# A change to a kernel

A Trainium2 kernel in raw Bass. Each change is traced through the code before it is run; then its result is given, and at the end why.

## The inputs

The reference program's inputs, by name, type and shape:

~~~text
x: float32 [8, 256, 128]
ctx_1024: float32 [8, 1601, 128]
itok_BxSx64_0_2047: int32 [8, 256, 64]
L0_xattn_Wq: float32 [128, 128]
L0_xattn_bq: float32 [128]
L0_xattn_Wkv: float32 [128, 256]
L0_xattn_bkv: float32 [256]
L0_xattn_Wo: float32 [128, 128]
L0_xattn_bo: float32 [128]
L0_ffn_w1: float32 [8, 352, 128]
L0_ffn_w2: float32 [8, 128, 352]
L0_ffn_w3: float32 [8, 352, 128]
L0_ffn_new_w1: float32 [1, 352, 128]
L0_ffn_new_w2: float32 [1, 128, 352]
L0_ffn_new_w3: float32 [1, 352, 128]
L0_ffn_gate_weight: float32 [8, 128]
L0_ffn_new_gate_weight: float32 [1, 128]
L0_ffn_gate_bias: float32 [1]
L1_xattn_W_q: float32 [128, 128]
L1_xattn_W_kv_down: float32 [128, 128]
L1_xattn_W_kv_up: float32 [256, 128]
L1_xattn_W_out: float32 [128, 128]
L1_ffn_gate_w: float32 [8, 128]
L1_ffn_w_gate: float32 [8, 128, 176]
L1_ffn_w_up: float32 [8, 128, 176]
L1_ffn_w_down: float32 [8, 176, 128]
L1_ffn_sw_gate: float32 [128, 176]
L1_ffn_sw_up: float32 [128, 176]
L1_ffn_sw_down: float32 [176, 128]
L1_ffn_shared_gate_w: float32 [1, 128]
~~~

## The kernel

This version passes the check below. Parts that the changes do not touch are left out, as marked.

~~~python
import numpy as np
import concourse.bass as bass
from concourse import mybir
from contextlib import ExitStack
P = 128
NB, NQ, D = 8, 256, 128
NS = NQ // P
NK = 1601
NK1 = 256
NIDX = 64
H, HD = 16, 8
NP = H // 2
SLOT = 64
KC = (NK + P - 1) // P
KLAST = NK - (KC - 1) * P
KC1 = NK1 // P
V1 = HD + 1
QPART = (0, 1, 2, 0, 1, 0)
KPART = (0, 0, 0, 1, 1, 2)
NT = len(QPART)
KROWS = NT * HD
MROWS = KROWS + 3
SCALE = float(HD) ** -0.5
EPS = 1e-5
NE = 9
I0, I1 = 352, 176
F0, F1 = NE * I0, NE * I1
NC0 = (F0 + P - 1) // P
J0 = 3
TAIL = I1 - P
NT1 = (NE + 1) // 2
NEG = -1e30
NPS = 6
NHID = 10
NBANK = 7
QW, QG = 8, 4
QD = 32
TWO_ONES = float(np.array([1.0, 1.0], np.float32).view(np.uint16)[1::2].copy().view(np.float32)[0])
NM = 4
KM = (NK + NM - 1) // NM
MMAX = 512
def rows(c, total):
    return min(P, total - c * P)
def build(nc, x, ctx_in, itok, Wq, bq, Wkv, bkv, Wo, bo, w1, w2, w3, nw1, nw2, nw3, gw, ngw, gb,
          Wq1, Wd1, Wu1, Wout1, gw1, wg, wu, wd, swg, swu, swd, sgw, out):
    f32, bf16, i32, u32 = mybir.dt.float32, mybir.dt.bfloat16, mybir.dt.int32, mybir.dt.uint32
    ALU, ACT, AX = mybir.AluOpType, mybir.ActivationFunctionType, mybir.AxisListType.X
    k_parts = nc.dram_tensor("k_parts", [2, 3, P, NK], bf16, kind="Internal").ap()
    k1_parts = nc.dram_tensor("k1_parts", [3, P, NK1], bf16, kind="Internal").ap()
    with ExitStack() as es:
        def sb(name, shape, dt=f32):
            return es.enter_context(nc.sbuf_tensor(name, shape, dt))
        def psum(name, width):
            return es.enter_context(nc.psum_tensor(name, [P, width], f32))
        wq_sb, wkv_sb, wo_sb = sb("wq_sb", [P, D]), sb("wkv_sb", [P, 2 * D]), sb("wo_sb", [P, D])
        wq1T, wd1T, wu1T, wo1T = sb("wq1T", [P, D]), sb("wd1T", [P, D]), sb("wu1T", [P, 2 * D]), sb("wo1T", [P, D])
        bqs = sb("bqs", [P, D])
        bo_bc = sb("bo_bc", [P, D])
        bk_col, bv_col = sb("bk_col", [P, 1]), sb("bv_col", [P, 1])
        gb_bc = sb("gb_bc", [P, NE])
        gT = [sb("gT0", [P, NE]), sb("gT1", [P, NE])]
        w1T, w3T, w2T = sb("w1T", [P, F0]), sb("w3T", [P, F0]), sb("w2T", [P, NE * J0, D])
        wg_sb, wu_sb, wd_sb = (sb(n, [P, NE + NT1, P]) for n in ("wg_sb", "wu_sb", "wd_sb"))
        sq_nat = sb("sq_nat", [P, 5, P])
        ident, identb = sb("ident", [P, P]), sb("identb", [P, P], bf16)
        iota_f, iotab = sb("iota_f", [P, P]), sb("iotab", [P, P], bf16)
        comb = sb("comb", [P, 2 * V1])
        xs = [sb(f"x{k}", [P, NS, D]) for k in range(3)]
        xn = sb("xn", [P, NS, D])
        xnT = [sb("xnT0", [P, NQ]), sb("xnT1", [P, NQ])]
        stats, mv = sb("stats", [P, NS, 6]), sb("mv", [P, NS, 2])
        veps, rstd, neg_half = (sb(n, [P, NS, 1]) for n in ("veps", "rstd", "neg_half"))
        euler = sb("euler", [P, NS, NE])
        big = sb("big", [P, 7456])
        onehot = big[:, 0:1024].bitcast(bf16).rearrange("p (n q r) -> p n q r", q=QW, r=P)
        qst1 = big[:, 1024:2048].bitcast(bf16).rearrange("p (s h r) -> p s h r", s=NS, r=SLOT)
        qa1 = big[:, 2048:3072].bitcast(bf16).rearrange("p (a s q) -> p a s q", a=NP, s=NS)
        probs1 = big[:, 3072:5120].rearrange("p (n q) -> p n q", q=512)
# ... lines 79 to 114 left out
        cntT = [sb("cntT", [P, KC1, NQ]), sq_nat[:, 0:4, :].rearrange("p a b -> p (a b)").rearrange("p (c q) -> p c q", c=KC1)]
        maskT, maskq = sb("maskT", [P, KC1, NQ], bf16), sb("maskq", [P, NS, NK1], bf16)
# ... lines 117 to 125 left out
        def sem(name):
            return es.enter_context(nc.semaphore(name))
# ... lines 128 to 132 left out
        f_psum, f_read, m_psum, u_read = (sem(n) for n in ("f_psum", "f_read", "m_psum", "u_read"))
        nm_ready, m_ready, pv_done, oT_ready, at_ready = (sem(n) for n in ("nm_ready", "m_ready", "pv_done", "oT_ready", "at_ready"))
        m1_ready, mulp, at1_ready = (sem(n) for n in ("m1_ready", "mulp", "at1_ready"))
# ... lines 136 to 142 left out
        w_in, w2_in, w3_in, stage_psum, stage_dve, stage_act, const_ready, pre_dve, kst_one, pre_bv, pre_psum, pre_bo = (
            sem(n) for n in ("w_in", "w2_in", "w3_in", "stage_psum", "stage_dve", "stage_act", "const_ready", "pre_dve", "kst_one", "pre_bv", "pre_psum", "pre_bo"))
        class Steps:
            def __init__(self, eng, s):
                self.eng, self.s, self.n = eng, s, 0
            def do(self, ins):
                self.n += 1
                ins.then_inc(self.s, 1)
            def wait(self):
                self.eng.wait_ge(self.s, self.n)
            def link(self, ins):
                self.do(ins)
                self.wait()
# ... lines 156 to 175 left out
        PARTS = NS * NM
        NH0 = NP * PARTS
        NG = (KC + 1) // 2
        NGB = NP * NG
        O_AT, C_AT = 1, 2
        NCNT = P // QW
        def chunks(j):
            return range(2 * j, min(2 * j + 2, KC))
        chunk0 = [(0, e, j) for e in range(NE) for j in range(J0)]
        chunk1 = []
        for e in range(NE):
            if e % 2 == 0:
                chunk1.append((1, NE + e // 2, 0))
            chunk1.append((1, e, 0))
        CH = chunk0 + chunk1
        NCH = len(CH)
        def chunk_rows(u):
            l, e, j = CH[u]
            if l == 0:
                return min(P, I0 - j * P)
            return P if e < NE else (SLOT + TAIL if 2 * (e - NE) + 1 < NE else TAIL)
        def down_pieces(l, e):
            if l == 0:
                return [(chunk0.index((0, e, j)), 0, min(P, I0 - j * P), 2 * e + j if j < J0 - 1 else len(whole) + e) for j in range(J0)]
            o = SLOT * (e % 2)
            tail = NE + e // 2
            return [(len(chunk0) + chunk1.index((1, e, 0)), 0, P, e), (len(chunk0) + chunk1.index((1, tail, 0)), o, o + TAIL, tail)]
        def last_down(own):
            b, u = divmod(own, NCH)
            return "dn", b, max(e for e in range(2 * NE) if u in [piece[0] for piece in down_pieces(*divmod(e, NE))])
        F_NEED = {"s0": 1, "s1": 1, "ctx": 1, "key": 1, "val": 1, "lat": 1, "kv1": 1, "all0": 1, "all1": 1, "w1": 1}
        M_NEED = {"part": 2, "pair1": 2, "xT4": 1, "pq0": 1, "mq": 1, "aT0": 1, "o0": 1, "xT1": 1, "gate0": 1, "xT2": 1, "pq1": 1,
                  "aT1": 1, "o1": 1, "xT3": 1, "gate1": 1, "dn": 1, "q0": 1, "c0": 1, "cnt": 1, "q1": 1, "c1": 1}
        SERIAL = ("key", "n4a", "n1a", "n2a", "n3a", "le0", "le1")
        XL, CL = 56.0, 0.75
        EARLY = 32
        Y1 = XL - 1.0
        Y0 = Y1 + CL * len(chunk1)
        R = Y0 + CL * len(chunk0) + 1.6
        EARLY_STEP = (R - 2.4 - Y1 - 1.4) / (EARLY - 1)
        def order():
            at = []
            def put(t, kind, b, n=0):
                at.append((t, len(at), kind, b, n))
# ... lines 220 to 276 left out
        EV = order()
        fill, slot, rel, place, u_free, serial = {}, {}, {}, {}, {}, {}
# ... lines 279 to 293 left out
        at = {ev: k for k, ev in enumerate(EV)}
# ... lines 295 to 302 left out
            def since(k):
                return -1 if last[k] is None else given[last[k]]
# ... lines 305 to 317 left out
        def norm_no(kind, b):
            return count[kind + "a", b, 0]
        @block.sync
        def _(sp):
            def load_ctx(b):
                sp.dma_start(ctx_sb[:, 0:KC - 1, :],
                             ctx_in[b:b + 1, 0:(KC - 1) * P, :].rearrange("a (c p) d -> p (a c) d", p=P)).then_inc(ctx_in_s, 16)
                sp.dma_start(ctx_sb[0:KLAST, KC - 1, :],
                             ctx_in[b:b + 1, (KC - 1) * P:NK, :].rearrange("a k d -> (a k) d")).then_inc(ctx_in_s, 16)
# ... lines 327 to 338 left out
            for k, (a, b) in enumerate(((gw, ngw), (gw1, sgw))):
                sp.dma_start(gT_nat[k][0:8, :], a).then_inc(w_in, 16)
                sp.dma_start(gT_nat[k][8:9, :], b).then_inc(w_in, 16)
            sp.dma_start(wkv_sb[:, :], Wkv).then_inc(w2_in, 16)
            sp.dma_start(bk_col[:, :], bkv[0:D].rearrange("(p a) -> p a", a=1)).then_inc(w2_in, 16)
            sp.dma_start(bv_col[:, :], bkv[D:2 * D].rearrange("(p a) -> p a", a=1)).then_inc(w2_in, 16)
            sp.dma_start(bo_bc[:, :], bo.partition_broadcast(P)).then_inc(w2_in, 16)
            sp.dma_start(bqs[:, :], bq.partition_broadcast(P)).then_inc(w2_in, 16)
            sp.dma_start(gb_bc[:, 8:9], gb.partition_broadcast(P)).then_inc(w2_in, 16)
            sp.dma_start(wq_sb[:, :], Wq).then_inc(w2_in, 16)
            sp.dma_start(wo_sb[:, :], Wo).then_inc(w2_in, 16)
            def load_late():
                sp.wait_ge(pre_dve, 10)
                for dst, a, s in ((wg_sb, wg, swg), (wu_sb, wu, swu)):
                    sp.dma_start(dst[:, 0:8, :], a[:, :, 0:P].rearrange("e d i -> d e i")).then_inc(w3_in, 16)
                    sp.dma_start(dst[:, 8, :], s[:, 0:P]).then_inc(w3_in, 16)
                    for h in range(2):
                        sp.dma_start(dst[:, NE:NE + 4, SLOT * h:SLOT * h + TAIL],
                                     a.rearrange("(k h) d i -> h d k i", h=2)[h, :, :, P:I1]).then_inc(w3_in, 16)
                    sp.dma_start(dst[:, NE + 4, 0:TAIL], s[:, P:I1]).then_inc(w3_in, 16)
                sp.dma_start(wd_sb[:, 0:8, :], wd[:, 0:P, :].rearrange("e i d -> i e d")).then_inc(w3_in, 16)
                sp.dma_start(wd_sb[:, 8, :], swd[0:P, :]).then_inc(w3_in, 16)
                for h in range(2):
                    sp.dma_start(wd_sb[SLOT * h:SLOT * h + TAIL, NE:NE + 4, :],
                                 wd.rearrange("(k h) i d -> h i k d", h=2)[h, P:I1, :, :]).then_inc(w3_in, 16)
                sp.dma_start(wd_sb[0:TAIL, NE + 4, :], swd[P:I1, :]).then_inc(w3_in, 16)
            nkey = 0
            for kind, b, n in EV:
                if kind == "ldx":
                    if b >= 3:
                        sp.wait_ge(out_stored, 16 * (b - 2))
                    sp.dma_start(xs[b % 3][:, :, :], x[b:b + 1].rearrange("a (s p) d -> p (a s) d", p=P)).then_inc(x_in, 16)
                    if b >= 1:
                        sp.wait_ge(idxf_ready, b)
                    sp.dma_start(idx_i[:, :, :], itok[b:b + 1].rearrange("a (s p) k -> p (a s) k", p=P)).then_inc(idx_in, 16)
                elif kind == "ldc":
                    if b >= 1:
                        sp.wait_ge(f_psum, fill["ctx", b - 1, 3] + 1)
                    load_ctx(b)
                    if b == 0:
                        load_late()
                elif kind == "key":
# ... lines 381 to 391 left out
                    if n == 4:
                        sp.wait_ge(kw_done, 48 * nkey)
                        if b >= 1:
                            sp.wait_ge(f_psum, fill["s1", b - 1, NP - 1] + 1)
                        else:
                            sp.wait_ge(kst_one, 2)
                        for term in range(NT):
                            src = k1_parts[KPART[term]].rearrange("(a h d) k -> h d a k", h=2, d=HD)
                            for hh in range(2):
                                r = SLOT * hh + HD * term
                                sp.dma_start(k1st[r:r + HD, :, :], src[hh]).then_inc(k1st_in, 16)
                elif kind == "rel":
                    if n == 0:
# ... lines 405 to 407 left out
                    if b >= 1:
                        sp.wait_ge(f_psum, fill["s0", b - 1, NG * (2 * n + 2) - 1] + 1)
                    for term in range(NT):
                        src = k_parts[b % 2, KPART[term]].rearrange("(a h d) k -> h d a k", h=2, d=HD)
                        for hh in range(2):
                            r = SLOT * hh + HD * term
                            sp.dma_start(kst[r:r + HD, 2 * n:2 * n + 2, 0:NK], src[hh, :, 2 * n:2 * n + 2, :]).then_inc(kst_in[n], 16)
                elif kind == "out":
                    sp.wait_ge(out_ready, b + 1)
# ... lines 417 to 419 left out
        def _(pe):
            def keep_clock(n, bank=quarter[1]):
                for _ in range(n):
                    pe.matmul(bank, identb[:, :], identb[:, :].unsqueeze(1).to_broadcast([P, 4, P]), start=True, stop=True)
            def context_T(bank, g):
                for c in range(4 * g, min(4 * g + 4, KC)):
                    kn = rows(c, NK)
                    m = pe.transpose(bank[:, (c % 4) * P:(c % 4) * P + kn], ctx_sb[0:kn, c, :], ident[0:kn, 0:kn])
                return m
            def halves_T(bank, src):
                for s in range(NS):
                    m = pe.transpose(bank[:, s * P:(s + 1) * P], src(s), ident[:, :])
                return m
            def project(bank, src, w):
                for s in range(NS):
                    m = pe.matmul(bank[:, s * P:(s + 1) * P], src[:, s * P:(s + 1) * P], w, start=True, stop=True)
                return m
            def gate(bank, l):
                for s in range(NS):
                    m = pe.matmul(bank[:, s * NE:(s + 1) * NE], xnT[l][:, s * P:(s + 1) * P], gT[l][:, :], start=True, stop=True)
                return m
            def all_queries(bank, q, half):
                for k in range(8):
                    p, s = divmod(half * 8 + k, NS)
                    m = pe.transpose(bank[:, k * P:(k + 1) * P], q[:, s, 2 * p:2 * p + 2, :].rearrange("p h r -> p (h r)"), identb[:, :])
                return m
            def pair_queries(bank, q, p):
                for s in range(NS):
                    m = pe.transpose(bank[:, s * P:(s + 1) * P], q[:, s, 2 * p:2 * p + 2, :].rearrange("p h r -> p (h r)"), identb[:, :])
                return m
            def combine(bank, o):
                for s in range(NS):
                    m = pe.matmul(bank[:, s * 2 * V1:(s + 1) * 2 * V1], o[:, s * P:(s + 1) * P], comb[:, :], start=True, stop=True)
                return m
            def free_bank(ev):
                if f_free[ev] > 0:
                    pe.wait_ge(f_read, f_free[ev])
                if u_free[ev] > 0:
                    pe.wait_ge(u_read, u_free[ev])
                return quarter[place[ev][0]]
            def max_part(b, k):
# ... lines 461 to 464 left out
                if k % (4 * PARTS) == 0:
                    pe.wait_ge(f_read, fill["all0", b, p // 4] + 1)
                free_bank(("part", b, k))
                own = [quarter[q] for q in place["part", b, k]]
# ... lines 469 to 473 left out
            def scores(b, g):
# ... lines 475 to 481 left out
                for c in chunks(j):
                    kn = rows(c, NK)
                    for hh in range(2):
                        o = SLOT * hh
                        m = pe.matmul(own[hh][0:kn, (c % 2) * NQ:(c % 2 + 1) * NQ], kst[o:o + SLOT, p, c * P:c * P + kn],
                                      qp[o:o + SLOT, p % 2, :], start=True, stop=True)
                m.then_inc(f_psum, 1)
            def weigh(b, g):
                p, j = divmod(g, NG)
                pe.wait_ge(f_read, fill["s0", b, g] + 1)
                if j == 0 and NP * b + p >= 1:
                    pe.wait_ge(oT_ready, NP * b + p)
# ... lines 494 to 501 left out
            def max_pair(b, p):
                free_bank(("pair1", b, p))
                own = [quarter[q] for q in place["pair1", b, p]]
                if p == 0:
                    pe.wait_ge(k1st_in, 16 * 2 * NT * (b + 1))
                    pe.wait_ge(u_read, rel["mq", b, 0] + 1)
                pe.wait_ge(f_read, fill["all1", b, p // 4] + 1)
                for hh in range(2):
                    pe.matmul(own[hh], identb[:, :], maskq[:, :, :].rearrange("p s k -> p (s k)"), start=True, stop=False)
                for s in range(NS):
                    for hh in range(2):
                        o = SLOT * hh
                        m = pe.matmul(own[hh][:, s * NK1:(s + 1) * NK1], qa1[o:o + SLOT, p, s, :], k1st[o:o + SLOT, p, :],
                                      start=False, stop=(s == NS - 1))
                m.then_inc(m_psum, 1)
            def scores1(b, p):
                pe.wait_ge(u_read, rel["q1", b, p] + 1)
                free_bank(("s1", b, p))
                own = [quarter[k] for k in place["s1", b, p]]
                for hh in range(2):
                    pe.matmul(own[hh], identb[:, :], maskT[:, :, :].rearrange("p c q -> p (c q)"), start=True, stop=False)
                for c in range(KC1):
                    for hh in range(2):
                        o = SLOT * hh
                        m = pe.matmul(own[hh][:, c * NQ:(c + 1) * NQ], k1st[o:o + SLOT, p, c * P:(c + 1) * P], qp1[o:o + SLOT, p % 2, :],
                                      start=False, stop=(c == KC1 - 1))
                m.then_inc(f_psum, 1)
            def weigh1(b, p):
                bank = free_bank(("w1", b, p))
                pe.wait_ge(mulp, NP * b + p + 1)
                for c in range(KC1):
                    for hh in range(2):
                        q = QD * (2 * hh + c)
                        v = c * H * V1 + (2 * p + hh) * V1
                        m = pe.matmul(bank[q:q + QD, 0:NQ], v1_all[:, v:v + QD], probs1[:, (2 * p + hh) % 4, c * NQ:(c + 1) * NQ],
                                      start=True, stop=True, tile_position=(0, q))
                m.then_inc(f_psum, 1)
            def gate_up(b, u):
                l, e, j = CH[u]
# ... lines 541 to 546 left out
                if b == 0 and u == len(chunk0):
                    pe.wait_ge(w3_in, 16 * 15)
                wa, wb = ([w[:, e * I0 + j * P:e * I0 + j * P + n] for w in (w1T, w3T)] if l == 0 else [w[:, e, 0:n] for w in (wg_sb, wu_sb)])
                pe.matmul(g[0:n, 0:NQ], wa, xnT[l][:, :], start=True, stop=True)
                pe.matmul(g[0:n, NQ:2 * NQ], wb, xnT[l][:, :], start=True, stop=True).then_inc(gu_ready, 1)
            def down(b, e):
                l, own = divmod(e, NE)
                bank = free_bank(("dn", b, e))
                pieces = down_pieces(l, own)
                pe.wait_ge(u_read, rel["gu", b, max(u for u, _, _, _ in pieces)] + 1)
                w = (w2T, wd_sb)[l]
                for s in range(NS):
                    for k, (u, r0, r1, at) in enumerate(pieces):
                        m = pe.matmul(bank[:, s * P:(s + 1) * P], hid[r0:r1, (NCH * b + u) % NHID, s * P:(s + 1) * P], w[r0:r1, at, :],
                                      start=(k == 0), stop=(k == len(pieces) - 1))
                m.then_inc(m_psum, 1)
# ... lines 563 to 573 left out
            for k in range(2):
                pe.wait_ge((stage_dve, stage_act)[k], (len(stages) + 1 - k) // 2)
            pe.wait_ge(w2_in, 16 * 8)
            pe.wait_ge(pre_bv, 1)
            pe.matmul(quarter[1][:, 0:D], xn[:, 0, :], wo_sb[:, :], start=True, stop=True).then_inc(pre_psum, 1)
            pe.wait_ge(pre_bo, 1)
            for ev in EV:
# ... lines 581 to 591 left out
                elif kind == "ctx":
                    if n == 0:
                        pe.wait_ge(ctx_in_s, 32 * (b + 1))
                    context_T(free_bank(ev), n).then_inc(f_psum, 1)
                elif kind == "key" and n < 4:
                    bank = free_bank(ev)
                    pe.wait_ge(f_read, fill["ctx", b, n] + 1)
                    w = min(MMAX, NK - n * MMAX)
                    pe.matmul(bank[:, 0:w], wkv_sb[:, 0:D], ctxT[:, n * MMAX:n * MMAX + w], start=True, stop=True).then_inc(f_psum, 1)
                elif kind == "key":
                    bank = free_bank(ev)
                    pe.wait_ge(f_read, fill["lat", b, 0] + 1)
                    pe.matmul(bank[:, 0:NK1], wu1T[:, 0:D], cT[:, :], start=True, stop=True).then_inc(f_psum, 1)
                elif kind == "val":
                    bank = free_bank(ev)
                    pe.wait_ge(f_read, fill["ctx", b, n] + 1)
                    for c in range(4 * n, min(4 * n + 4, KC)):
                        kn = rows(c, NK)
                        m = pe.matmul(bank[0:kn, (c % 4) * P:(c % 4 + 1) * P], ctxT[:, c * P:c * P + kn], wkv_sb[:, D:2 * D], start=True, stop=True)
                    m.then_inc(f_psum, 1)
                elif kind == "lat":
                    bank = free_bank(ev)
                    pe.matmul(bank[:, 0:NK1], wd1T[:, :], ctxT[:, 0:NK1], start=True, stop=True).then_inc(f_psum, 1)
                elif kind == "kv1":
                    bank = free_bank(ev)
                    for c in range(KC1):
                        m = pe.matmul(bank[:, c * P:(c + 1) * P], cT[:, c * P:(c + 1) * P], wu1T[:, D:2 * D], start=True, stop=True)
                    m.then_inc(f_psum, 1)
                elif kind == "all0":
                    bank = free_bank(ev)
                    pe.wait_ge(qst_ready, b + 1)
                    all_queries(bank.bitcast(bf16), qst, n).then_inc(f_psum, 1)
                elif kind == "q0":
                    bank = free_bank(ev)
# ... lines 626 to 674 left out
                elif kind == "all1":
                    bank = free_bank(ev)
                    pe.wait_ge(qst1_ready, b + 1)
                    all_queries(bank.bitcast(bf16), qst1, n).then_inc(f_psum, 1)
                elif kind == "pair1":
                    max_pair(b, n)
# ... lines 681 to 688 left out
                elif kind == "c1":
                    bank = free_bank(ev)
                    pe.wait_ge(f_read, fill["w1", b, n] + 1)
                    combine(bank, oT1).then_inc(m_psum, 1)
                elif kind == "aT1":
# ... lines 694 to 703 left out
                    gate(bank, 1).then_inc(m_psum, 1)
        @block.scalar
        def _(act):
            def copy(o, i):
                return act.activation(o, i, ACT.Copy)
            for g, (dst, srcs) in enumerate(stages):
                if g % 2 == 1:
                    act.wait_ge(stage_psum, g + 1)
                    np_, w = dst.shape
                    copy(dst, quarter[g % 4][0:np_, 0:w]).then_inc(stage_act, 1)
            act.wait_ge(stage_psum, len(stages))
            act.wait_ge(w2_in, 16 * 8)
            act.wait_ge(pre_dve, 10)
            for ev in EV:
                kind, b, n = ev
                if kind in F_NEED:
                    e = fill[ev]
                    bank = quarter[place[ev][0]]
                    act.wait_ge(f_psum, e + 1)
                if kind == "s0":
                    p, j = divmod(n, NG)
                    kn, w = rows(2 * j, NK), NQ * len(chunks(j))
                    own = NGB * b + n
                    if own >= 3:
                        act.wait_ge(pv_done, own - 2)
                    own_banks = um[:, :].rearrange("p (h k) -> p h k", k=512)[0:kn, place[ev][0]:place[ev][-1] + 1, 0:w]
                    k = (2 * own) % NPS
                    act.activation(probs[0:kn, k:k + 2, 0:w], own_banks, ACT.Exp).then_inc(f_read, 1)
                elif kind == "gu":
                    own, nr = NCH * b + n, chunk_rows(n)
                    act.wait_ge(gu_ready, own + 1)
                    if own >= NHID:
                        act.wait_ge(m_psum, slot[last_down(own - NHID)] + 1)
                    act.activation(hid[0:nr, own % NHID, :], quarter[place[ev][0]][0:nr, 0:NQ], ACT.Silu).then_inc(th_ready, 1)
                elif kind == "ev0":
                    act.wait_ge(pv_done, NGB * b + NG * (n + 1))
                    if NP * b + n >= 1:
                        act.wait_ge(m_psum, slot["c0", b - (n == 0), (n - 1) % NP] + 1)
                    copy(oT[:, :], ob[:, 0:NQ]).then_inc(oT_ready, 1)
                elif kind == "ctx":
                    w = min(MMAX, NK - n * MMAX)
                    copy(ctxT[:, n * MMAX:n * MMAX + w], bank[:, 0:w]).then_inc(f_read, 1)
                elif kind == "key":
                    c = count[ev]
                    w = min(MMAX, NK - n * MMAX) if n < 4 else NK1
                    if c >= 2:
                        act.wait_ge(kp_ready, c - 1)
                        act.wait_ge(kw_done, 48 * (c - 1))
                    if n < 4:
                        act.activation(kf[:, 0:w], bank[:, 0:w], ACT.Identity, bias=bk_col[:, 0:1]).then_inc(kf_ready, 1)
                    else:
                        copy(kf[:, 0:w], bank[:, 0:w]).then_inc(kf_ready, 1)
                    act.wait_ge(kf_ready, c)
                    copy(kpart[0][:, 0:w], kf[:, 0:w]).then_inc(kp0_ready, 1)
                    act.wait_ge(kp0_ready, c).then_inc(f_read, 1)
                elif kind == "val":
                    nc_ = min(4, KC - 4 * n)
                    kn = rows(4 * n, NK)
                    copy(vaug[b % 2][0:kn, 4 * n:4 * n + nc_, :, 0:HD],
                         bank[0:kn, 0:nc_ * P].rearrange("p (c h d) -> p c h d", c=nc_, h=H)).then_inc(f_read, 1)
                elif kind == "lat":
                    copy(cT[:, :], bank[:, 0:NK1]).then_inc(f_read, 1)
                elif kind == "kv1":
                    copy(v1aug[:, :, :, 0:HD], bank[:, 0:NK1].rearrange("p (c h d) -> p c h d", c=KC1, h=H)).then_inc(f_read, 1)
                elif kind == "all0":
                    copy(qa[:, 4 * n:4 * n + 4, :, :].rearrange("p a s q -> p (a s q)"), bank.bitcast(bf16)).then_inc(f_read, 1)
                elif kind == "all1":
                    copy(qa1[:, 4 * n:4 * n + 4, :, :].rearrange("p a s q -> p (a s q)"), bank.bitcast(bf16)).then_inc(f_read, 1)
                elif kind == "s1":
                    if n >= 2:
                        act.wait_ge(f_psum, fill["w1", b, n - 2] + 1)
                    k = (2 * n) % 4
                    own_banks = um[:, :].rearrange("p (h k) -> p h k", k=512)[:, place[ev][0]:place[ev][-1] + 1, :]
                    act.activation(probs1[:, k:k + 2, :], own_banks, ACT.Exp).then_inc(f_read, 1)
                elif kind == "w1":
                    if NP * b + n >= 1:
                        act.wait_ge(m_psum, slot["c1", b - (n == 0), (n - 1) % NP] + 1)
                    copy(oT1, bank[:, 0:NQ]).then_inc(f_read, 1)
                elif kind == "le1":
                    act.wait_ge(lz_ready, count[ev])
                    act.activation(le[:, :, :], lz[:, :, :], ACT.Exp).then_inc(le_ready, 1)
        @block.vector
        def _(dve):
            def norm_stats(src, st):
                for s in range(NS):
                    st.do(dve.bn_stats(stats[:, s, :], src[:, s, :]))
                st.wait()
                for s in range(NS):
                    st.do(dve.bn_aggr(mv[:, s, :], stats[:, s, :]))
                st.wait()
                dve.tensor_scalar(veps[:, :, :], mv[:, :, 1:2], EPS, None, ALU.add).then_inc(mv_ready, 1)
            def norm_apply(n, src):
                dve.wait_ge(rstd_ready, n)
                for s in range(NS):
                    m = dve.tensor_scalar(xn[:, s, :], src[:, s, :], mv[:, s, 0:1], rstd[:, s, :], ALU.subtract, ALU.mult)
                m.then_inc(ln_ready, 1)
            def high_parts(q, st):
                st.link(dve.tensor_copy(q[:, :, :, 0:8], qs[:, :, :, :]))
                return dve.tensor_tensor(qres[:, :, :, :], qs[:, :, :, :], q[:, :, :, 0:8], ALU.subtract)
            def normalise(r, a, k, st):
                st.link(dve.reciprocal(k[:, :, :], r[:, :, :, HD]))
                return dve.tensor_tensor(a[:, :, :, :], r[:, :, :, 0:HD], k[:, :, :].unsqueeze(3).to_broadcast([P, NS, H, HD]), ALU.mult)
            def routing(l, b, st):
                dve.wait_ge(le_ready, count[f"le{l}", b, 0])
                if l == 0:
                    st.link(dve.tensor_scalar(lz[:, :, :], le[:, :, :], 1.0, None, ALU.add))
                    st.link(dve.reciprocal(ls[:, :, :], lz[:, :, :]))
                else:
                    st.link(dve.tensor_reduce(lsum[:, :], le[:, :, 0:8], AX, ALU.add))
                    st.link(dve.reciprocal(lrec[:, :], lsum[:, :]))
                    st.link(dve.tensor_tensor(ls[:, :, 0:8], le[:, :, 0:8], lrec[:, :].unsqueeze(2).to_broadcast([P, NS, 8]), ALU.mult))
                    st.do(dve.tensor_scalar(lz[:, :, 8:9], le[:, :, 8:9], 1.0, None, ALU.add))
                n = (NE, 8)[l]
                for s in range(NS):
                    st.do(dve.max(top[:, s, :], ls[:, s, 0:n]))
                st.wait()
                for s in range(NS):
                    st.do(dve.max_index(topi[:, s, :], top[:, s, :], ls[:, s, 0:n]))
                st.do(dve.scalar_tensor_tensor(out=wden[:, :], in0=top[:, :, 0], scalar=(1e-20, 0.0)[l], in1=top[:, :, 1],
                                               op0=ALU.add, op1=ALU.add))
                st.wait()
                st.do(dve.tensor_copy(topf[:, :, :], topi[:, :, 0:2]))
                st.link(dve.reciprocal(wrec[:, :], wden[:, :]))
                st.do(dve.scalar_tensor_tensor(out=wtop[:, :, :], in0=top[:, :, 0:2], scalar=1.0, in1=wrec[:, :].unsqueeze(2).to_broadcast([P, NS, 2]),
                                               op0=ALU.mult, op1=ALU.mult))
                st.link(dve.tensor_tensor(pick[:, :, :, 0:n].rearrange("p s t e -> p (s t) e"), iota_f[:, 0:n].unsqueeze(1).to_broadcast([P, 2 * NS, n]),
                                          topf[:, :, :].rearrange("p s t -> p (s t)").unsqueeze(2).to_broadcast([P, 2 * NS, n]), ALU.is_equal))
                st.link(dve.tensor_tensor(pick[:, :, :, 0:n].rearrange("p s t e -> p (s t) e"), pick[:, :, :, 0:n].rearrange("p s t e -> p (s t) e"),
                                          wtop[:, :, :].rearrange("p s t -> p (s t)").unsqueeze(2).to_broadcast([P, 2 * NS, n]), ALU.mult))
                if l == 1:
                    st.do(dve.reciprocal(cw[1][:, :, 8:9], lz[:, :, 8:9]))
                st.link(dve.tensor_tensor(cw[l][:, :, 0:n], pick[:, :, 0, 0:n], pick[:, :, 1, 0:n], ALU.add))
            def queries0(bank, b, st):
                if b >= 1:
                    dve.wait_ge(m_psum, slot["q0", b - 1, NP - 1] + 1)
                    dve.wait_ge(qst_ready, b)
                st.do(dve.memset(qst[:, :, :, KROWS:MROWS], 0.0))
                dve.scalar_tensor_tensor(out=qs[:, :, :, :].rearrange("p s h d -> p s (h d)"),
                                         in0=bank[:, 0:NQ].rearrange("p (s n) -> p s n", s=NS), scalar=SCALE,
                                         in1=bqs[:, :].unsqueeze(1).to_broadcast([P, NS, D]), op0=ALU.mult, op1=ALU.add).then_inc(u_read, 1)
                dve.wait_ge(u_read, rel["pq0", b, 0] + 1)
                st.wait()
                high_parts(qst, st).then_inc(qres_ready, 1)
            def gate_scores1(bank, st):
                g = bank[:, 0:NS * NE].rearrange("p (s e) -> p s e", s=NS)
                st.link(dve.tensor_reduce(lneg[:, :], g[:, :, 0:8], AX, ALU.max, negate=True))
                st.link(dve.tensor_scalar(lz[:, :, 8:9], g[:, :, 8:9], -1.0, None, ALU.mult))
                dve.tensor_tensor(lz[:, :, 0:8], g[:, :, 0:8], lneg[:, :].unsqueeze(2).to_broadcast([P, NS, 8]), ALU.add).then_inc(u_read, 1)
            st = Steps(dve, dve_step)
            dve.memset(gb_bc[:, 0:8], 0.0).then_inc(pre_dve, 1)
            for k in range(2):
                dve.memset(vaug[k][:, :, :, HD:V1], 1.0).then_inc(pre_dve, 1)
            dve.memset(v1_all[:, :], 1.0).then_inc(pre_dve, 1)
            dve.memset(qst[:, :, :, :], 0.0).then_inc(pre_dve, 1)
            dve.memset(neg_half[:, :, :], -0.5).then_inc(pre_dve, 1)
            dve.memset(euler[:, :, :], float(np.e)).then_inc(pre_dve, 1)
            dve.memset(ob[:, :], 0.0).then_inc(pre_dve, 1)
            dve.memset(wg_sb[:, NE:NE + NT1, :], 0.0).then_inc(pre_dve, 1)
            dve.memset(wu_sb[:, NE:NE + NT1, :], 0.0).then_inc(pre_dve, 1)
            for g, (dst, srcs) in enumerate(stages):
                if g % 2 == 0:
                    dve.wait_ge(stage_psum, g + 1)
                    np_, w = dst.shape
                    dve.tensor_copy(dst, quarter[g % 4][0:np_, 0:w]).then_inc(stage_dve, 1)
            dve.wait_ge(stage_psum, len(stages))
            dve.memset(kst[:, :, :].rearrange("p a k -> p (a k)").bitcast(f32), TWO_ONES).then_inc(kst_one, 1)
            dve.memset(k1st[:, :, :].rearrange("p a k -> p (a k)").bitcast(f32), TWO_ONES).then_inc(kst_one, 1)
            dve.wait_ge(w2_in, 16 * 8)
            dve.tensor_copy(xn[:, 0, :], bv_col[:, 0:1].to_broadcast([P, P])).then_inc(pre_bv, 1)
            st.do(dve.tensor_scalar(bqs[:, :], bqs[:, :], SCALE, None, ALU.mult))
            dve.wait_ge(pre_psum, 1)
            dve.tensor_tensor(bo_bc[:, :], quarter[1][:, 0:D], bo_bc[:, :], ALU.add).then_inc(pre_bo, 1)
            dve.wait_ge(pre_dve, 10)
            st.wait()
            for ev in EV:
                kind, b, n = ev
                X = xs[b % 3]
                if kind in M_NEED:
                    bank = quarter[place[ev][0]]
                    pair = um[:, :].rearrange("p (h k) -> p h k", k=512)[:, place[ev][0]:place[ev][-1] + 1, :]
                    dve.wait_ge(m_psum, slot[ev] + 1)
                if kind == "part":
                    u, j = divmod(n, NM)
                    p, s = divmod(u, NS)
                    own = NP * b + p
# ... lines 889 to 891 left out
                    dve.tensor_reduce(mx[:, p % 2, s, :, j], pair[:, :, 0:w], AX, ALU.max,
                                      negate=True).then_inc(u_read, 1)
                    if n % PARTS == PARTS - 1:
                        dve.wait_ge(u_read, rel[ev] + 1)
                        if own >= 2:
                            dve.wait_ge(m_ready, own - 1)
                        dve.tensor_reduce(nm[:, p % 2, :, :].rearrange("p s h -> p (s h)"), mx[:, p % 2, :, :, :].rearrange("p s h j -> p (s h) j"),
                                          AX, ALU.min).then_inc(nm_ready, 1)
                elif kind == "hd":
                    own, nr = NCH * b + n, chunk_rows(n)
                    g, h = quarter[place["gu", b, n][0]], hid[0:nr, own % NHID, :]
                    dve.wait_ge(th_ready, own + 1)
                    dve.tensor_tensor(h, h, g[0:nr, NQ:2 * NQ], ALU.mult).then_inc(u_read, 1)
                elif kind == "dn":
                    l, e = divmod(n, NE)
# ... lines 907 to 914 left out
                elif kind == "q0":
                    if NP * b + n >= 2:
                        dve.wait_ge(f_psum, fill["s0", b - (n < 2), NG * ((n - 2) % NP) + NG - 1] + 1)
                    dve.tensor_copy(qp[:, n % 2, :], bank.bitcast(bf16)[:, 0:NQ]).then_inc(u_read, 1)
                elif kind == "q1":
                    if NP * b + n >= 2:
                        dve.wait_ge(f_psum, fill["s1", b - (n < 2), (n - 2) % NP] + 1)
                    dve.tensor_copy(qp1[:, n % 2, :], bank.bitcast(bf16)[:, 0:NQ]).then_inc(u_read, 1)
                elif kind in ("c0", "c1"):
# ... lines 924 to 928 left out
                elif kind == "cnt":
                    dve.tensor_copy(cntT[b % 2].rearrange("p c (s q) -> p q s c", s=NS)[:, QW * n:QW * (n + 1), :, :],
                                    bank[:, 0:QW * NS * KC1].rearrange("p (q s c) -> p q s c", s=NS, c=KC1)).then_inc(u_read, 1)
                elif kind == "eq":
                    dve.wait_ge(onediff_ready, NCNT * b + n + 1)
# ... lines 934 to 969 left out
                elif kind == "gate0":
                    g = bank[:, 0:NS * NE].rearrange("p (s e) -> p s e", s=NS)
                    dve.tensor_tensor(ls[:, :, :], g, gb_bc[:, :].unsqueeze(1).to_broadcast([P, NS, NE]), ALU.add).then_inc(u_read, 1)
                    dve.wait_ge(u_read, rel[ev] + 1)
                    dve.tensor_scalar(lz[:, :, :], ls[:, :, :], -1.0, None, ALU.mult).then_inc(lz_ready, 1)
                elif kind == "gate1":
                    gate_scores1(bank, st)
                    dve.wait_ge(u_read, rel[ev] + 1).then_inc(lz_ready, 1)
                elif kind == "rt0":
                    routing(0, b, st)
                elif kind == "rt1":
                    routing(1, b, st)
                elif kind == "msk":
                    dve.wait_ge(u_read, rel["cnt", b, NCNT - 1] + 1)
                    if b >= 1:
                        dve.wait_ge(f_psum, fill["s1", b - 1, NP - 1] + 1)
                    dve.tensor_scalar(maskT[:, :, :], cntT[b % 2][:, :, :], 0.0, NEG, ALU.is_equal, ALU.mult).then_inc(mask_ready, 1)
                elif kind == "mq":
                    dve.tensor_copy(maskq[:, :, :].rearrange("p s k -> p (s k)"), bank.bitcast(bf16)[:, 0:NS * NK1]).then_inc(u_read, 1)
                elif kind == "pq1":
                    st.do(dve.memset(qst1[:, :, :, KROWS:SLOT], 0.0))
                    dve.tensor_scalar(qs[:, :, :, :], bank[:, 0:NQ].rearrange("p (s h d) -> p s h d", s=NS, h=H), SCALE, None,
                                      ALU.mult).then_inc(u_read, 1)
                    dve.wait_ge(u_read, rel[ev] + 1)
                    st.wait()
                    high_parts(qst1, st).then_inc(qres1_ready, 1)
                elif kind == "pair1":
                    dve.tensor_reduce(mx1[:, n, :, :], pair.rearrange("p h (s k) -> p h s k", k=NK1),
                                      AX, ALU.max, negate=True).then_inc(u_read, 1)
        @block.gpsimd
        def _(pool):
            def rstd_of(n):
                pool.wait_ge(mv_ready, n)
                pool.tensor_tensor(rstd[:, :, :], veps[:, :, :], neg_half[:, :, :], ALU.pow).then_inc(rstd_ready, 1)
            def next_indices(b, st):
                pool.wait_ge(idxt_ready, b + 1)
                if b >= 1:
                    pool.wait_ge(m_psum, slot["cnt", b - 1, NCNT - 1] + 1)
                st.link(pool.tensor_scalar(idx_hi[:, :], idx_t[:, :], float(P), None, ALU.is_ge))
# ... lines 1009 to 1016 left out
            def low_parts(q, res_ready, ready, n, st):
                pool.wait_ge(res_ready, n)
                st.link(pool.tensor_copy(q[:, :, :, 8:16], qres[:, :, :, :]))
                st.link(pool.tensor_tensor(q[:, :, :, 16:24], qres[:, :, :, :], q[:, :, :, 8:16], ALU.subtract))
                st.link(pool.tensor_copy(q[:, :, :, 24:40], q[:, :, :, 0:16]))
                pool.tensor_copy(q[:, :, :, 40:48], q[:, :, :, 0:8]).then_inc(ready, 1)
            def max_parts(q, src, p, ready, n, st):
                def col(t):
                    return q[:, :, 2 * p:2 * p + 2, KROWS + t]
                st.link(pool.tensor_copy(col(0), src))
                st.link(pool.tensor_tensor(nmr[:, :, :], src, col(0), ALU.subtract))
                st.link(pool.tensor_copy(col(1), nmr[:, :, :]))
                pool.tensor_tensor(col(2), nmr[:, :, :], col(1), ALU.subtract).then_inc(ready, 1)
                pool.wait_ge(ready, n)
# ... lines 1031 to 1034 left out
            st.wait()
            pool.affine_select(out=ident[:, :], in_=ident[:, :], compare_op=ALU.not_equal, fill=1.0, base=0,
                               pattern=[[-1, P]], channel_multiplier=1).then_inc(const_ready, 1)
            pool.affine_select(out=identb[:, :], in_=identb[:, :], compare_op=ALU.not_equal, fill=1.0, base=0,
                               pattern=[[-1, P]], channel_multiplier=1).then_inc(const_ready, 1)
            st.do(pool.tensor_copy(iota_f[:, :], iota_i[:, :]))
            st.do(pool.tensor_copy(iotab[:, :], iota_i[:, :]))
            st.do(pool.memset(idx_c[:, :, :], 0.0))
            st.link(pool.memset(comb[:, :], 0.0))
            for t in range(4):
                part = comb[QD * t:QD * (t + 1), V1 * (t // 2):V1 * (t // 2 + 1)]
                st.link(pool.affine_select(out=part, in_=part, compare_op=ALU.not_equal, fill=1.0, base=0,
                                           pattern=[[-1, V1]], channel_multiplier=1))
            pool.wait_ge(pre_dve, 10)
            pool.wait_ge(stage_psum, len(stages))
            for ev in EV:
                kind, b, n = ev
                X = xs[b % 3]
                if kind == "part" and n % PARTS == PARTS - 1:
                    p = n // PARTS
                    pool.wait_ge(nm_ready, NP * b + p + 1)
                    max_parts(qst, nm[:, p % 2, :, :], p, m_ready, NP * b + p + 1, st)
                elif kind == "df":
                    own, q = divmod(QG * n, QW)
                    if q == 0 and NCNT * b + own >= 2:
                        prev = NCNT * b + own - 2
# ... lines 1061 to 1070 left out
                elif kind == "xT4":
                    if b == 0:
                        pool.wait_ge(pre_bo, 1)
                    pool.wait_ge(ln_ready, norm_no("n4", b))
                    pool.tensor_tensor(X[:, :, :], X[:, :, :], bo_bc[:, :].unsqueeze(1).to_broadcast([P, NS, D]), ALU.add).then_inc(xb_ready, 1)
                elif kind == "idx":
                    next_indices(b, st)
# ... lines 1078 to 1081 left out
                elif kind == "key":
                    c = count[ev]
                    w = min(MMAX, NK - n * MMAX) if n < 4 else NK1
                    pool.wait_ge(kp0_ready, c)
                    pool.tensor_tensor(kf[:, 0:w], kf[:, 0:w], kpart[0][:, 0:w], ALU.subtract).then_inc(kres_ready, 1)
                    pool.wait_ge(kres_ready, c)
                    pool.tensor_copy(kpart[1][:, 0:w], kf[:, 0:w]).then_inc(kp1_ready, 1)
                    pool.wait_ge(kp1_ready, c)
                    pool.tensor_tensor(kpart[2][:, 0:w], kf[:, 0:w], kpart[1][:, 0:w], ALU.subtract).then_inc(kp_ready, 1)
                elif kind == "pair1":
                    pool.wait_ge(u_read, rel[ev] + 1)
                    max_parts(qst1, mx1[:, n, :, :].rearrange("p h s -> p s h"), n, m1_ready, NP * b + n + 1, st)
                elif kind == "mu":
                    k = (2 * n) % 4
                    pool.wait_ge(f_read, fill["s1", b, n] + 1)
                    pool.tensor_tensor(probs1[:, k:k + 2, :], probs1[:, k:k + 2, :],
                                       cntT[b % 2].rearrange("p c q -> p (c q)").unsqueeze(1).to_broadcast([P, 2, 512]), ALU.mult).then_inc(mulp, 1)
                elif kind == "le0":
                    pool.wait_ge(lz_ready, count[ev])
                    pool.tensor_tensor(le[:, :, :], euler[:, :, :], lz[:, :, :], ALU.pow).then_inc(le_ready, 1)
_INS = ['x', 'ctx_1024', 'itok_BxSx64_0_2047', 'L0_xattn_Wq', 'L0_xattn_bq', 'L0_xattn_Wkv', 'L0_xattn_bkv', 'L0_xattn_Wo',
        'L0_xattn_bo', 'L0_ffn_w1', 'L0_ffn_w2', 'L0_ffn_w3', 'L0_ffn_new_w1', 'L0_ffn_new_w2', 'L0_ffn_new_w3',
        'L0_ffn_gate_weight', 'L0_ffn_new_gate_weight', 'L0_ffn_gate_bias', 'L1_xattn_W_q', 'L1_xattn_W_kv_down',
        'L1_xattn_W_kv_up', 'L1_xattn_W_out', 'L1_ffn_gate_w', 'L1_ffn_w_gate', 'L1_ffn_w_up', 'L1_ffn_w_down',
        'L1_ffn_sw_gate', 'L1_ffn_sw_up', 'L1_ffn_sw_down', 'L1_ffn_shared_gate_w']
def kernel(**inputs):
    import numpy as _np
    import concourse.bacc as _bacc
    from concourse.bass_utils import run_bass_kernel_spmd as _run
    nc = _bacc.Bacc("TRN2", target_bir_lowering=False, num_devices=1)
    arrays, args = {}, []
    for name in _INS:
        a = _np.ascontiguousarray(inputs[name])
        arrays[f"in_{name}"] = a
        args.append(nc.dram_tensor(f"in_{name}", a.shape, mybir.dt.from_np(a.dtype), kind="ExternalInput").ap())
    args.append(nc.dram_tensor("out_0", (NB, NQ, D), mybir.dt.float32, kind="ExternalOutput").ap())
# ... lines 1118 to 1121 left out
~~~

## The check

Each version is built for the chip and then run in the instruction-level simulator with its race detector on. The run must end, and the outputs must be finite and agree with the reference within bounds. A version can fail by a data race, a semaphore race, a deadlock, NaN or inf, wrong values, a read of memory that it has not written, or a refusal by the build. The simulator fills memory that was never written with NaN and refuses most reads of bytes that still belong to an earlier tile.

## Change 1, to the kernel above

~~~diff
--- before.py
+++ after.py
@@ -29,9 +29,9 @@
 J0 = 3
 TAIL = I1 - P
 NT1 = (NE + 1) // 2
-NEG = -1e30
+NEG, BIG = -1e30, 3e38
 NPS = 6
-NHID = 10
+NHID = 8
 NBANK = 7
 QW, QG = 8, 4
 QD = 32
@@ -60,7 +60,7 @@
         gb_bc = sb("gb_bc", [P, NE])
         gT = [sb("gT0", [P, NE]), sb("gT1", [P, NE])]
         w1T, w3T, w2T = sb("w1T", [P, F0]), sb("w3T", [P, F0]), sb("w2T", [P, NE * J0, D])
-        wg_sb, wu_sb, wd_sb = (sb(n, [P, NE + NT1, P]) for n in ("wg_sb", "wu_sb", "wd_sb"))
+        wg_sb, wu_sb, wd_sb = (sb(n, [P, NE + k, P]) for n, k in (("wg_sb", NT1), ("wu_sb", NT1), ("wd_sb", NE)))
         sq_nat = sb("sq_nat", [P, 5, P])
         ident, identb = sb("ident", [P, P]), sb("identb", [P, P], bf16)
         iota_f, iotab = sb("iota_f", [P, P]), sb("iotab", [P, P], bf16)
@@ -193,13 +193,11 @@
             l, e, j = CH[u]
             if l == 0:
                 return min(P, I0 - j * P)
-            return P if e < NE else (SLOT + TAIL if 2 * (e - NE) + 1 < NE else TAIL)
+            return P
         def down_pieces(l, e):
             if l == 0:
                 return [(chunk0.index((0, e, j)), 0, min(P, I0 - j * P), 2 * e + j if j < J0 - 1 else len(whole) + e) for j in range(J0)]
-            o = SLOT * (e % 2)
-            tail = NE + e // 2
-            return [(len(chunk0) + chunk1.index((1, e, 0)), 0, P, e), (len(chunk0) + chunk1.index((1, tail, 0)), o, o + TAIL, tail)]
+            return [(len(chunk0) + chunk1.index((1, k, 0)), 0, P, at) for k, at in ((e, e), (NE + e // 2, NE + e))]
         def last_down(own):
             b, u = divmod(own, NCH)
             return "dn", b, max(e for e in range(2 * NE) if u in [piece[0] for piece in down_pieces(*divmod(e, NE))])
@@ -348,7 +346,7 @@
             sp.dma_start(wq_sb[:, :], Wq).then_inc(w2_in, 16)
             sp.dma_start(wo_sb[:, :], Wo).then_inc(w2_in, 16)
             def load_late():
-                sp.wait_ge(pre_dve, 10)
+                sp.wait_ge(pre_dve, 11)
                 for dst, a, s in ((wg_sb, wg, swg), (wu_sb, wu, swu)):
                     sp.dma_start(dst[:, 0:8, :], a[:, :, 0:P].rearrange("e d i -> d e i")).then_inc(w3_in, 16)
                     sp.dma_start(dst[:, 8, :], s[:, 0:P]).then_inc(w3_in, 16)
@@ -359,9 +357,9 @@
                 sp.dma_start(wd_sb[:, 0:8, :], wd[:, 0:P, :].rearrange("e i d -> i e d")).then_inc(w3_in, 16)
                 sp.dma_start(wd_sb[:, 8, :], swd[0:P, :]).then_inc(w3_in, 16)
                 for h in range(2):
-                    sp.dma_start(wd_sb[SLOT * h:SLOT * h + TAIL, NE:NE + 4, :],
+                    sp.dma_start(wd_sb[SLOT * h:SLOT * h + TAIL, NE:NE + 8, :].rearrange("p (k h) d -> p k h d", h=2)[:, :, h, :],
                                  wd.rearrange("(k h) i d -> h i k d", h=2)[h, P:I1, :, :]).then_inc(w3_in, 16)
-                sp.dma_start(wd_sb[0:TAIL, NE + 4, :], swd[P:I1, :]).then_inc(w3_in, 16)
+                sp.dma_start(wd_sb[0:TAIL, 2 * NE - 1, :], swd[P:I1, :]).then_inc(w3_in, 16)
             nkey = 0
             for kind, b, n in EV:
                 if kind == "ldx":
@@ -518,13 +516,11 @@
                 pe.wait_ge(u_read, rel["q1", b, p] + 1)
                 free_bank(("s1", b, p))
                 own = [quarter[k] for k in place["s1", b, p]]
-                for hh in range(2):
-                    pe.matmul(own[hh], identb[:, :], maskT[:, :, :].rearrange("p c q -> p (c q)"), start=True, stop=False)
                 for c in range(KC1):
                     for hh in range(2):
                         o = SLOT * hh
                         m = pe.matmul(own[hh][:, c * NQ:(c + 1) * NQ], k1st[o:o + SLOT, p, c * P:(c + 1) * P], qp1[o:o + SLOT, p % 2, :],
-                                      start=False, stop=(c == KC1 - 1))
+                                      start=True, stop=True)
                 m.then_inc(f_psum, 1)
             def weigh1(b, p):
                 bank = free_bank(("w1", b, p))
@@ -713,7 +709,7 @@
                     copy(dst, quarter[g % 4][0:np_, 0:w]).then_inc(stage_act, 1)
             act.wait_ge(stage_psum, len(stages))
             act.wait_ge(w2_in, 16 * 8)
-            act.wait_ge(pre_dve, 10)
+            act.wait_ge(pre_dve, 11)
             for ev in EV:
                 kind, b, n = ev
                 if kind in F_NEED:
@@ -860,6 +856,7 @@
             dve.memset(ob[:, :], 0.0).then_inc(pre_dve, 1)
             dve.memset(wg_sb[:, NE:NE + NT1, :], 0.0).then_inc(pre_dve, 1)
             dve.memset(wu_sb[:, NE:NE + NT1, :], 0.0).then_inc(pre_dve, 1)
+            dve.memset(wd_sb[:, NE:2 * NE, :], 0.0).then_inc(pre_dve, 1)
             for g, (dst, srcs) in enumerate(stages):
                 if g % 2 == 0:
                     dve.wait_ge(stage_psum, g + 1)
@@ -873,7 +870,7 @@
             st.do(dve.tensor_scalar(bqs[:, :], bqs[:, :], SCALE, None, ALU.mult))
             dve.wait_ge(pre_psum, 1)
             dve.tensor_tensor(bo_bc[:, :], quarter[1][:, 0:D], bo_bc[:, :], ALU.add).then_inc(pre_bo, 1)
-            dve.wait_ge(pre_dve, 10)
+            dve.wait_ge(pre_dve, 11)
             st.wait()
             for ev in EV:
                 kind, b, n = ev
@@ -981,8 +978,6 @@
                     routing(1, b, st)
                 elif kind == "msk":
                     dve.wait_ge(u_read, rel["cnt", b, NCNT - 1] + 1)
-                    if b >= 1:
-                        dve.wait_ge(f_psum, fill["s1", b - 1, NP - 1] + 1)
                     dve.tensor_scalar(maskT[:, :, :], cntT[b % 2][:, :, :], 0.0, NEG, ALU.is_equal, ALU.mult).then_inc(mask_ready, 1)
                 elif kind == "mq":
                     dve.tensor_copy(maskq[:, :, :].rearrange("p s k -> p (s k)"), bank.bitcast(bf16)[:, 0:NS * NK1]).then_inc(u_read, 1)
@@ -1045,7 +1040,7 @@
                 part = comb[QD * t:QD * (t + 1), V1 * (t // 2):V1 * (t // 2 + 1)]
                 st.link(pool.affine_select(out=part, in_=part, compare_op=ALU.not_equal, fill=1.0, base=0,
                                            pattern=[[-1, V1]], channel_multiplier=1))
-            pool.wait_ge(pre_dve, 10)
+            pool.wait_ge(pre_dve, 11)
             pool.wait_ge(stage_psum, len(stages))
             for ev in EV:
                 kind, b, n = ev
@@ -1094,8 +1089,9 @@
                 elif kind == "mu":
                     k = (2 * n) % 4
                     pool.wait_ge(f_read, fill["s1", b, n] + 1)
-                    pool.tensor_tensor(probs1[:, k:k + 2, :], probs1[:, k:k + 2, :],
-                                       cntT[b % 2].rearrange("p c q -> p (c q)").unsqueeze(1).to_broadcast([P, 2, 512]), ALU.mult).then_inc(mulp, 1)
+                    pool.scalar_tensor_tensor(out=probs1[:, k:k + 2, :], in0=probs1[:, k:k + 2, :], scalar=BIG,
+                                              in1=cntT[b % 2].rearrange("p c q -> p (c q)").unsqueeze(1).to_broadcast([P, 2, 512]),
+                                              op0=ALU.min, op1=ALU.mult).then_inc(mulp, 1)
                 elif kind == "le0":
                     pool.wait_ge(lz_ready, count[ev])
                     pool.tensor_tensor(le[:, :, :], euler[:, :, :], lz[:, :, :], ALU.pow).then_inc(le_ready, 1)
~~~

### Trace

1. Hunks in diff order.
 - Constants: `BIG = 3e38` is new; `NHID` goes 10 to 8 (the `hid` ring).
 - `wd_sb` grows from 14 to 18 slots of [128,128]; `wg_sb` and `wu_sb` keep 14.
 - `chunk_rows` gives 128 for every layer-1 chunk.
 - `down_pieces` for layer 1 uses 128 rows for the tail, with weight slot `NE + e`.
 - SP, ACT, DVE and Pool wait for `pre_dve` 11; DVE gains an 11th memset, on `wd_sb`.
 - `load_late` spreads the tail rows of `wd` over slots 9 to 17.
 - `scores1` loses its mask matmuls, and its products become `start=True, stop=True`.
 - `msk` loses its wait on `f_psum`.
 - `mu` becomes a Pool `scalar_tensor_tensor`, min then mult.

2. Space. `wd_sb` grows by 4 * 128 * 4 = 2048 bytes per partition. The declaration of `hid` is left out. It is a matmul operand next to fp32 weights, so two slots fewer of 256 fp32 would free 2 * 1024 = 2048 bytes. The total cannot be formed from the printed lines, and no net growth is visible.

3. Count of `pre_dve`. The increments are gb_bc 1, vaug 3, v1_all 4, qst 5, neg_half 6, euler 7, ob 8, wg 9, wu 10, wd 11. All come from DVE, and every printed wait asks for 11, so the count is met exactly. The DMAs into `wd_sb` follow `sp.wait_ge(pre_dve, 11)`, so the memset and the loads are ordered.

4. Tail weights. For h=0, `wd_sb[0:48, 9:17]` split as (k h) and indexed h=0 names slots 9, 11, 13, 15, which are experts 0, 2, 4, 6. For h=1, rows 64:112 go to slots 10, 12, 14, 16, which are experts 1, 3, 5, 7. Both sides have shape [48, 4, 128]. The shared expert 8 lands in slot 2*9-1 = 17 = NE+8, rows 0:48. This matches `NE + e` for e=0, 5, 8. The load count stays 5+5+5 = 15, matching `pe.wait_ge(w3_in, 16 * 15)`, which precedes the first layer-1 gate_up and therefore every layer-1 down on PE.

5. Does the 128-row tail product read garbage? Slots 9 to 13 of `wg_sb` and `wu_sb` are zeroed over all 128 columns. The loads fill columns 0:48 and 64:112 (only 0:48 for slot 13). With n=128, gate and up rows outside those are 0, so `Silu` gives 0 and the `hd` product 0. ACT writes `hid[0:nr]` with nr=128, and DVE multiplies the same rows. The two printed matmuls use `g[0:n...]`; the line setting n in gate_up is left out. For expert 0 the tail hid holds expert 1 in rows 64:112, finite, and slot 9 has zero there from the memset. For expert 1 the roles swap. The extra terms are exact zeros, and every byte read has a writer.

6. Ring of 8. `gu` waits for `last_down(own - NHID)`. In layer 0, chunk 8 reuses the slot of chunk 0, last read by dn 0, which needs chunks 0 to 2; dn 0 may trail chunk 2 by up to five chunks. In layer 1 the order is T0=27, e0=28, e1=29, T1=30, ..., T4=39, e8=40. T0 is last read by e1's down, which needs chunk 29; its slot is next used by own 35, six chunks after 29. T1=30 is last read by e3's down, needing chunk 32; reuse is at 38, again six. At the end, T4=39 and e8=40 are read by the down of e=8 and reused six or seven chunks into the next batch's sequence.
 Can ACT then block a PE event that stands ahead of the needed down? The event placement is in `order`, left out. The chunk spacing is `CL = 0.75`, so six chunks are 4.5 time units, while the printed margins around the chunk runs are 1.4 to 2.4 units. That suggests downs follow within a few chunks, but it does not prove it. The reuse stays data-safe because the wait is computed from the new pieces; only a stall could come of it. This remains a modest deadlock risk.

7. `scores1` without masks. Banks `own[0]` and `own[1]` each receive c=0 in columns 0:256 and c=1 in 256:512. The Trainium skill (PSUM page) states that a starting matmul clears the written bits of the whole bank on the quadrants, not the data. Nothing accumulates afterwards, so the c=0 columns survive c=1's start. Rows 0:64 and 64:128 are different row tiles, and that page warns against two row tiles in one bank; here hh=0 and hh=1 write different banks, so it closes. Every column is written.

8. Are unselected keys still excluded? The exponent is score minus the maximum over selected keys, since `max_pair` still adds `maskq`. A selected key gives at most about 1. An unselected one may exceed 1, even overflow to inf in `probs1`. Then `min(inf, 3e38) * 0 = 0`, because `cntT` is 0 exactly where the mask was. 3e38 is below the largest fp32 (about 3.4e38), so the scalar is finite. Without the min, inf * 0 would be NaN; the min comes first as `op0`. The results equal the former ones, where exp(-1e30) was 0. A simulator objection to inf itself would need a gap above about 88, which normalised activations make unlikely.

9. Operand rules of the new Pool instruction. Output, in0 and in1 are fp32 in SBUF, [128, 2, 512], with a stride-0 middle dimension for in1 as before; no PSUM operand. DVE issues the same instruction form in this kernel with a broadcast in1. The Trainium skill does not say whether Pool takes this opcode, so a small build risk stays. Its waits on `f_read` and its increment of `mulp` are unchanged, each core works on its own partitions, and the in-place pattern is identical.

10. The removed `msk` wait. It guarded `maskT` against the mask matmuls of the previous batch's `scores1`, now gone. Who else reads `maskT`? The `mq` bank is copied into `maskq`, so its PE side, left out, should transpose `maskT`. DVE's own `mq` event of b-1 runs `dve.wait_ge(m_psum, slot[ev] + 1)`, a PE completion, before `msk` of b, provided EV holds them in that order. In the passing version `msk` of b waited on s1(b-1, 7), which needs DVE's q1(b-1, 7) and, through the maximum parts, DVE's pair1(b-1, 7) and so mq(b-1). Those had to stand earlier in DVE's stream or the old kernel would have hung. No printed line makes that event order depend on the mask wait.

11. Transitive use of that wait. `maskq` is rewritten by mq(b) after DVE has waited on m_psum for pair1(b-1, 7), by the same order. `qp1` keeps its own s1 wait in `q1`. `cntT[b % 2]` is read later by Pool `mu`; an s1 completion precedes the corresponding `mu`, so the removed wait never protected that read. The order for it comes from mulp, weigh1, c1 and DVE's c1 wait. Nothing is left uncovered in the printed lines.

12. Weighing. No certain fault was found. The riskiest new access is the full-height tail product; `dve.memset(wd_sb[:, NE:2 * NE, :], 0.0)` with the wait for 11 closes it. The remaining possibilities, in order, are a stall from the shorter ring under the unseen event order, then a refusal of the Pool instruction. The forecast is a pass.

Verdict before the run: it passes the check (chance of passing: 82 in 100).

### Result

The version was refused by the build.

~~~text
ValueError: I-22811: Engine Pool is invalid for TensorScalarPtr instruction. Must be DVE. A scalar_tensor_tensor runs only on the Vector engine (DVE), and the compiler refuses the program. Use nc.vector.scalar_tensor_tensor
  line 1114, in kernel: build(nc, *args)
  line 994, in build: @block.gpsimd
  line 1092, in _: pool.scalar_tensor_tensor(out=probs1[:, k:k + 2, :], in0=probs1[:, k:k + 2, :], scalar=BIG,
~~~

## Trying a fix

Step 9 left open whether Pool takes this opcode, and I-22811 settles it: `scalar_tensor_tensor` in `mu`, line 1092, is for DVE only. The repair keeps the clamp on Pool as a `tensor_scalar` with `ALU.min`, waits for it through `st.link`, then multiplies by `cntT`; no other printed Pool line uses it.

~~~diff
--- before.py
+++ after.py
@@ -1090,7 +1090,7 @@
                     k = (2 * n) % 4
                     pool.wait_ge(f_read, fill["s1", b, n] + 1)
-                    pool.scalar_tensor_tensor(out=probs1[:, k:k + 2, :], in0=probs1[:, k:k + 2, :], scalar=BIG,
-                                              in1=cntT[b % 2].rearrange("p c q -> p (c q)").unsqueeze(1).to_broadcast([P, 2, 512]),
-                                              op0=ALU.min, op1=ALU.mult).then_inc(mulp, 1)
+                    st.link(pool.tensor_scalar(probs1[:, k:k + 2, :], probs1[:, k:k + 2, :], BIG, None, ALU.min))
+                    pool.tensor_tensor(probs1[:, k:k + 2, :], probs1[:, k:k + 2, :],
+                                       cntT[b % 2].rearrange("p c q -> p (c q)").unsqueeze(1).to_broadcast([P, 2, 512]), ALU.mult).then_inc(mulp, 1)
                 elif kind == "le0":
                     pool.wait_ge(lz_ready, count[ev])
~~~

Pool already runs `tensor_scalar` and this `tensor_tensor` in the passing kernel. `st.link` raises its count by one and waits, so the product reads the clamped values, and `mulp` still rises once per pair after the product. The new risk is `ALU.min` on Pool, a small one. The build stopped before any simulation, so a stall from `NHID = 8` under the left-out event order could still show; a pass remains more likely. Chance of passing: 82 in 100.

The patched version passed the check.

The run confirms that Pool takes `tensor_scalar` with `ALU.min` and that eight `hid` slots end without a stall in the simulator; the patched version was not run on a chip. The patch cures the fault for the check. It gives up the fused form: each `mu` now holds two Pool instructions with a wait between them, since the second reads what the first writes. The DVE loop is another place where the fused form could stand.

## Why change 1 failed

The deciding rule comes from the build's message: a `scalar_tensor_tensor` runs only on the Vector engine. Shapes, dtypes, memory and semaphores play no part, since the engine alone decides the refusal. Before the change, `mu` was protected by a plain `tensor_tensor` on Pool; the printed `scalar_tensor_tensor` calls were all on `dve`.

On a chip. The build refuses this version, so no program exists and nothing reaches a chip.

The trace in hindsight. Step 9 went wrong. It left whether Pool takes the opcode as "a small build risk". Its support, "DVE issues the same instruction form in this kernel", concerns another engine and shows nothing about Pool. The printed code gave the warning: every earlier printed `scalar_tensor_tensor` is on `dve`, in `routing` and `queries0`, while the printed Pool arithmetic uses `tensor_tensor`, `tensor_scalar` and `tensor_copy`. The new call was therefore the first printed one of its form on Pool, and should have ranked above the ring stall in step 12.

The ring stall that step 6 left open did not occur in the patched version, which keeps the eight slots.

To carry over. When a change replaces an instruction on Pool by another form, check that Pool itself takes that form; a `scalar_tensor_tensor` belongs on the Vector engine, and its use there is no evidence for Pool.
